# A change to a kernel

A Trainium2 kernel in raw Bass. Each change is traced through the code before it is run; then its result is given, and at the end why.

## The kernel

This version passes the check below. Parts that the changes do not touch are left out, as marked.

~~~python
from contextlib import ExitStack
import concourse.bass as bass
from concourse import mybir
import numpy as np
F32, F32R, I32 = mybir.dt.float32, mybir.dt.float32r, mybir.dt.int32
ALU, ACT, AX = mybir.AluOpType, mybir.ActivationFunctionType, mybir.AxisListType
P = 128
NB, T, D = 8, 512, 512
KC = D // P
TPB = T // P
NT = NB * TPB
NPAIR = NB // 2
NS, TOPK = 64, 8
DQ, DH = D // 4, D // 2
HC = DH // P
GC = 3 * KC
REACH = 16.0
DEV = 128.0
WIN = 34
UNI, WS = WIN, WIN + 2
WG = 3
NG = -(-NB // WG)
WP = WG * WS
MASKED = 1.0e9
EPS = 1e-5
VECS = (("b1", HC), ("bih", GC), ("bhh", GC), ("bq", 1), ("bk", 1), ("ln_g", KC), ("ln_b", KC), ("bvp", KC))
SLOTS = NB * NS
LAG_BATCH = 2
LAG_TOPK, LAG_SI = LAG_BATCH * TPB, LAG_BATCH * TPB + 1
BIAS_STEP, GATES_STEP, GATES_A = KC, KC, 4
def is_int(v):
    return isinstance(v, int)
def live(v, lo=0, hi=NT):
    return not is_int(v) or lo <= v < hi
def wait(eng, sem, value):
    if not is_int(value) or value > 0:
        eng.wait_ge(sem, value)
def wait_apart(eng, sem, value, aside):
    wait(eng, sem, value)
    if not is_int(value):
        eng.sem_inc(aside, 1)
def program(nc, d):
# ... lines 43 to 45 left out
    cursor = {}
    def region(name, start):
        cursor[name] = start
    def place(name, shape, dt, where):
        size = int(np.prod(shape[1:])) * 4
        at = cursor[where]
        cursor[where] = -(-(at + size) // 32) * 32
        return nc.alloc_sbuf_tensor_at(name, shape, dt, offset=at)
    region("x", base)
    X = place("X", [P, NT * D], F32, "x")
# ... lines 56 to 60 left out
    WhhT = place("WhhT", [P, KC, 3 * D], F32, "early_x")
# ... lines 62 to 69 left out
    WihT = place("WihT", [P, KC, 3 * D], F32, "b1")
    Wv = place("Wv", [P, KC, D], F32, "b1")
    Wq = place("Wq", [P, KC, DQ], F32, "b1")
    Wk = place("Wk", [P, KC, DQ], F32, "b1")
    bvr = place("bvr", [1, D], F32, "b1")
    blockmask = place("blockmask", [P, P], F32, "b1")
    a2_start = max(cursor["a1"], cursor["b1"])
    region("a2", a2_start)
# ... lines 78 to 90 left out
    hT_hi = place("hT_hi", [P, KC, P], F32R, "a2")
    hT_lo = place("hT_lo", [P, KC, P], F32R, "a2")
    hn = place("hn", [P, D], F32, "a2")
    xin = place("xin", [P, TPB, D], F32, "a2")
    th = place("th", [P, D], F32, "a2")
    xh = place("xh", [P, D], F32, "a2")
    xs = place("xs", [P, D], F32, "a2")
    h1T = place("h1T", [P, HC, T], F32, "a2")
    region("early2", cursor["a2"] - HC * T * 4)
    persist_start = cursor["a2"]
    region("b2", a2_start)
    SnT = place("SnT", [P, KC, SLOTS], F32, "b2")
    gr = place("gr", [P, 2, SLOTS], F32, "b2")
    gz = place("gz", [P, 2, SLOTS], F32, "b2")
    gn = place("gn", [P, 2, SLOTS], F32, "b2")
    gd = place("gd", [P, 2, SLOTS], F32, "b2")
    qT = place("qT", [P, SLOTS], F32, "b2")
    kT = place("kT", [P, SLOTS], F32, "b2")
    V = place("V", [P, NPAIR, D], F32, "b2")
    sc = place("sc", [P, NPAIR, P], F32, "b2")
    at = place("at", [P, NPAIR, P], F32, "b2")
    atT = place("atT", [P, NPAIR, P], F32, "b2")
    yn = place("yn", [P, 2, D], F32, "b2")
    ynT = place("ynT", [P, 2, KC, P], F32, "b2")
    SV = place("SV", [P, NPAIR, D], F32, "b2")
    stage = place("stage", [P, 4, P], F32, "b2")
    nmax4, asum4, arec4 = (place(n, [P, NPAIR], F32, "b2") for n in ("nmax4", "asum4", "arec4"))
    stb, mrb, veb = (place(n, [P, w], F32, "b2") for n, w in (("stb", 6), ("mrb", 2), ("veb", 1)))
    assert cursor["b2"] <= persist_start
    region("keep", persist_start)
    alT = place("alT", [P, NPAIR * TPB, P], F32, "keep")
    siT = place("siT", [P, KC, SLOTS], F32, "keep")
    ghT = place("ghT", [P, GC, NS], F32, "keep")
    Wp = place("Wp", [P, KC, D], F32, "keep")
    ident = place("ident", [P, P], F32, "keep")
    ones = place("ones", [P, P], F32, "keep")
    A2 = place("A2", [P, TPB, 2 * NS], F32, "keep")
    slotT = place("slotT", [P, KC, NS], F32, "keep")
# ... lines 129 to 132 left out
    bpr = rows[32:33, :]
    def small(name, cols, dt=F32, rows=P):
        return place(name, [rows, cols], dt, "keep")
# ... lines 136 to 148 left out
    b1, bih, bhh, bq, bk, lng, lnb, bvp = (vecs[:, a:a + n] for a, (_, n) in zip(starts, VECS))
    def early(name, cols, dt=F32, rows=P):
        return place(name, [rows, cols], dt, "early2")
# ... lines 152 to 169 left out
    BANK = 512
    psum = ctx.enter_context(nc.psum_tensor("psum", [P, 8 * BANK], F32))
    banks = [psum[:, i * BANK:(i + 1) * BANK] for i in range(8)]
    trH, trX, OA, OB, H0, H1, LG, SI = banks
    HB = (H0, H1)
    HALF = D // 2
    SC = BANK - HALF - WS
    OUT = psum[:, 3 * BANK - HALF:3 * BANK + HALF]
    ALC, ATC = TPB * NS, TPB * NS + P
    def tile_x(t):
        return X[:, bass.ds(t * D, D)]
    sems = {}
    def S(name):
        if name not in sems:
            sems[name] = ctx.enter_context(nc.semaphore("s_" + name))
        return sems[name]
    def bc(ap, n, axis):
        shape = list(ap.shape)
        return ap.unsqueeze(axis).broadcast_to(shape[:axis] + [n] + shape[axis:])
    def mm3(pe, out, w_hi, w_lo, m_hi, m_lo, start, stop):
        pe.matmul(out, w_hi, m_hi, start=start, stop=False)
        pe.matmul(out, w_lo, m_hi, start=False, stop=False)
        return pe.matmul(out, w_hi, m_lo, start=False, stop=stop)
    x_v = d["x"].rearrange("(t p) n -> p t n", p=P)
    o_v = d["out"].rearrange("(t p) n -> p t n", p=P)
    def chunks(name, lo=0, n=KC):
        return d[name][lo * P:(lo + n) * P, :].rearrange("(c p) n -> p c n", p=P)
    block = ctx.enter_context(nc.Block())
    @block.sync
    def _(sp):
        for dst, src in ((win[:, :], d["win"]), (winrow[:, :], d["winrow"]), (leni[:, :], d["len"])):
# ... lines 201 to 228 left out
        def ahead(it):
            for j in range(TPB):
                sp.wait_ge(S("x2"), TPB * (it - 1) + j + 1)
                sp.dma_start(xin[:, j:j + 1, :], x_v[:, bass.ds(TPB * it + j, 1), :]).then_inc(S(f"x_in{j}"), 16)
        with sp.Fori(1, NB) as it:
            ahead(it)
        sp.wait_ge(S("cx"), NT)
        for j in range(GC // KC):
            sp.dma_start(WihT[:, :, j * D:(j + 1) * D], chunks("WihT")[:, :, j * D:(j + 1) * D]).then_inc(S(f"in_wih{j}"), 16)
        sp.dma_start(Wq[:, :, :], chunks("wq")).then_inc(S("in_qk"), 16)
        sp.dma_start(Wk[:, :, :], chunks("wk")).then_inc(S("in_qk"), 16)
        sp.dma_start(Wv[:, :, :], chunks("wv")).then_inc(S("in_v"), 16)
        sp.dma_start(bvr[:, :], d["bv"]).then_inc(S("in_v"), 16)
        sp.dma_start(blockmask[:, :], d["blockmask"]).then_inc(S("in_mask"), 16)
        with sp.Fori(0, NPAIR) as g:
            for i in range(2 * TPB):
# ... lines 245 to 249 left out
    def _(pool):
# ... lines 251 to 266 left out
        def keys(b):
            at = bass.ds(b * WS, WS)
            pool.tensor_copy(GW_hi[:, :, 0:WS], G_hi[:, :, at]).then_inc(S("keys"), 1)
            pool.tensor_copy(GW_lo[:, :, 0:WS], G_lo[:, :, at]).then_inc(S("keys"), 1)
# ... lines 271 to 283 left out
        def step(it, j):
            s = TPB * it + j
            r = s - 1
            if live(r):
                wait_apart(pool, S("th"), r + 1, S("aside_pool"))
                pool.tensor_tensor(tile_x(r), xin[:, (j - 1) % TPB, :], th[:, :], ALU.add).then_inc(S("x2"), 1)
            if live(s + 2):
                scalars1(s + 2)
            if live(r):
                wait_apart(pool, S("ag2"), r + 1, S("aside_pool"))
                pool.tensor_scalar(ve2[:, :], mr2[:, 1:2], EPS, None, ALU.add).then_inc(S("ve2"), 1)
                pool.wait_ge(S("ve2"), r + 1)
                pool.tensor_tensor(mr2[:, 1:2], ve2[:, :], neghalf[:, :], ALU.pow).then_inc(S("rs2"), 1)
                pool.wait_ge(S("rs2"), r + 1)
                pool.tensor_copy(mr2all[:, bass.ds(2 * r, 2)], mr2[:, :]).then_inc(S("mr2all"), 1)
            if live(s + 2):
                norm1(s + 2, (j + 2) % TPB)
            if j == TPB - 1 and live(it + 1, 0, NB):
                wait_apart(pool, S("sc"), s + 1, S("aside_pool"))
                keys(it + 1)
# ... lines 304 to 315 left out
            step(NB - 1 + j // TPB, j % TPB)
        for c in range(KC):
            pool.wait_ge(S("gn"), c + 1)
            pool.wait_ge(S("snt"), c - 1) if c > 1 else None
            pool.tensor_tensor(gd[:, c % 2, :].rearrange("p (b s) -> p b s", b=NB), bc(slotT[:, c, :], NB, 1),
                               gn[:, c % 2, :].rearrange("p (b s) -> p b s", b=NB), ALU.subtract).then_inc(S("gd"), 1)
        for g in range(NPAIR):
            pool.wait_ge(S("agb"), g + 1)
            pool.tensor_scalar(veb[:, :], mrb[:, 1:2], EPS, None, ALU.add).then_inc(S("veb"), 1)
            pool.wait_ge(S("veb"), g + 1)
            pool.tensor_tensor(mrb[:, 1:2], veb[:, :], neghalf[:, :], ALU.pow).then_inc(S("rsb"), 1)
        pool.wait_ge(S("half"), 2)
        pool.wait_ge(S("te"), NT)
        pool.wait_ge(S("sv"), NPAIR)
        def alpha_tiles(g):
            for i in range(2 * TPB):
                wait_apart(pool, S("oc"), 2 * TPB * g + i - 3, S("aside_pool"))
                par, q = i // TPB, i % TPB
                pool.tensor_tensor(stage[:, i % 4:i % 4 + 1, :], alT[:, bass.ds(TPB * g + q, 1), :],
                                   bc(half[:, par:par + 1].broadcast_to([P, P]), 1, 1), ALU.mult).then_inc(S("stage"), 1)
# ... lines 336 to 339 left out
    def _(v):
        count = {}
        def link(ins, name):
            count[name] = count.get(name, 0) + 1
            ins.then_inc(S(name), 1)
            v.wait_ge(S(name), count[name])
# ... lines 346 to 432 left out
        v.wait_ge(S("hb_mm"), 1)
        v.tensor_tensor(hb[:, :], banks[7][:, 0:HC], b1, ALU.add).then_inc(S("hb"), 1)
        g3 = lambda a: a.rearrange("p (j s) -> p j s", s=NS)
        def extras(s):
            if s == BIAS_STEP + 1:
                v.wait_ge(S("bp_mm"), 1)
                v.tensor_tensor(bpr, H1[32:33, :], bpr, ALU.add).then_inc(S("bp"), 1)
            if s == GATES_STEP + GATES_A:
                v.wait_ge(S("gh_mm"), GATES_A)
                v.tensor_tensor(ghT[:, 0:8, :], g3(SI[:, :]), bc(brz[:, 0:8], NS, 2), ALU.add).then_inc(S("gh"), 1)
            if s == GATES_STEP + GATES_A + 1:
                v.wait_ge(S("gh_mm"), GATES_A + 1)
                link(v.tensor_tensor(ghT[:, 8:12, :], g3(SI[:, 0:256]), bc(brz[:, 8:12], NS, 2), ALU.add), "rt")
                v.tensor_scalar(ghT[:, 8:12, :], ghT[:, 8:12, :], 0.5, None, ALU.mult).then_inc(S("gh"), 1)
# ... lines 447 to 522 left out
                v.tensor_scalar(A2[:, j, bass.ds(par * NS, NS)], kept[:, :], krec[:, :], None, ALU.mult).then_inc(S("a2"), 1)
# ... lines 524 to 533 left out
        for it in range(NB - 1, NB + 3):
            for j in range(TPB):
                step(it, j)
        b3 = lambda a: a.rearrange("p (b s) -> p b s", b=NB)
        for c in range(KC):
            w = c % 2
            v.wait_ge(S("gi"), 3 * c + 1)
            v.tensor_tensor(b3(gr[:, w, :]), b3(banks[3 * w][:, :]), bc(ghT[:, c, :], NB, 1), ALU.add).then_inc(S("gr_in"), 1)
            v.wait_ge(S("gi"), 3 * c + 2)
            v.tensor_tensor(b3(gz[:, w, :]), b3(banks[3 * w + 1][:, :]), bc(ghT[:, KC + c, :], NB, 1),
                            ALU.add).then_inc(S("gz_in"), 1)
            v.wait_ge(S("gr"), c + 1)
            wait(v, S("snt"), c - 1)
            v.scalar_tensor_tensor(b3(gn[:, w, :]), b3(gr[:, w, :]), 1.0, bc(ghT[:, 2 * KC + c, :], NB, 1),
                                   ALU.add, ALU.mult).then_inc(S("rhn"), 1)
            v.wait_ge(S("rhn"), c + 1)
            v.wait_ge(S("gi"), 3 * c + 3)
            v.tensor_tensor(gn[:, w, :], banks[3 * w + 2][:, :], gn[:, w, :], ALU.add).then_inc(S("gn_in"), 1)
            v.wait_ge(S("gz"), c + 1)
            v.wait_ge(S("gd"), c + 1)
            v.scalar_tensor_tensor(gz[:, w, :], gz[:, w, :], 1.0, gd[:, w, :], ALU.add, ALU.mult).then_inc(S("zd"), 1)
            v.wait_ge(S("zd"), c + 1)
            v.scalar_tensor_tensor(SnT[:, c, :], gz[:, w, :], 0.5, gn[:, w, :], ALU.mult, ALU.add).then_inc(S("snt"), 1)
        s3 = lambda a: a.rearrange("p (g n) -> p g n", g=NPAIR)
        v.wait_ge(S("in_mask"), 16)
        v.wait_ge(S("ss"), 1)
        link(v.scalar_tensor_tensor(sc[:, :, :], s3(banks[2][:, :]), float(DQ) ** -0.5, bc(blockmask[:, :], NPAIR, 1),
                                    ALU.mult, ALU.add), "sa")
        v.tensor_reduce(nmax4[:, :], sc[:, :, :], AX.X, ALU.max, negate=True).then_inc(S("smx"), 1)
        v.wait_ge(S("sex"), NPAIR)
        link(v.reciprocal(arec4[:, :], asum4[:, :]), "sa")
        v.tensor_tensor(at[:, :, :], at[:, :, :], bc(arec4[:, :], P, 2), ALU.mult).then_inc(S("satt"), 1)
        v.wait_ge(S("satT"), 1)
        v.tensor_copy(atT[:, :, :], s3(banks[3][:, :])).then_inc(S("atT"), 1)
        for g in range(NPAIR):
            yb = banks[4 + g]
            v.wait_ge(S("y"), g + 1)
            v.bn_stats(stb[:, :], yb[:, :]).then_inc(S("stb"), 1)
            v.wait_ge(S("stb"), g + 1)
            v.bn_aggr(mrb[:, :], stb[:, :]).then_inc(S("agb"), 1)
            v.wait_ge(S("rsb"), g + 1)
            wait(v, S("ytr"), g - 1)
            v.tensor_scalar(yn[:, g % 2, :], yb[:, :], mrb[:, 0:1], mrb[:, 1:2], ALU.subtract, ALU.mult).then_inc(S("yn"), 1)
            v.wait_ge(S("yn"), g + 1)
        with v.Fori(0, NPAIR) as g:
            for i in range(2 * TPB):
                t = 2 * TPB * g + i
                v.wait_ge(S("oc"), t + 1)
                v.tensor_tensor(tile_x(t), tile_x(t), banks[i % 4][:, :], ALU.add).then_inc(S("o"), 1)
    @block.scalar
    def _(act):
        for dst, src in ((slotT[:, :, :], chunks("slotT")), (w2_raw[:, :, :], chunks("w2", 0, HC)),
# ... lines 586 to 588 left out
        act.wait_ge(S("dist"), 2)
        act.activation(gw[0:WP, :], wcl[0:WP, :], ACT.Exp, scale=-1.0 / DEV).then_inc(S("gw"), 1)
        act.activation(gall[:, :], gall[:, :], ACT.Exp, scale=-1.0 / DEV).then_inc(S("gexp"), 1)
        act.wait_ge(S("gexp"), 1)
        act.mul(gall[:, :], gall[:, :], 1.0 / T).then_inc(S("gall"), 1)
        def high_h(t):
            act.wait_ge(S("t1"), t + 1)
            act.copy(hT_hi[:, :, :], trH[:, :].rearrange("p (c n) -> p c n", c=KC)).then_inc(S("hh"), 1)
        def step(it, j):
            s = TPB * it + j
            par_x = (it if j >= 2 else it + 1) % 2
            k, m = s - LAG_TOPK, s - LAG_SI
            if j == 3 and live(it - 1, 0, NB):
                b = it - 1
                for o in range(HC):
                    act.wait_ge(S("w1"), HC * b + o + 1)
                    wait(act, S("lg"), b)
                    act.activation(h1T[:, o, :], HB[o][:, :], ACT.Gelu, bias=hb[:, o:o + 1]).then_inc(S("ge"), 1)
            if live(s):
# ... lines 608 to 645 left out
        for it in range(NB - 1, NB + 3):
            for j in range(TPB):
                step(it, j)
        for c in range(KC):
            w = c % 2
            act.wait_ge(S("gr_in"), c + 1)
            act.activation(gr[:, w, :], gr[:, w, :], ACT.Tanh, scale=0.5).then_inc(S("gr"), 1)
            act.wait_ge(S("gz_in"), c + 1)
            act.activation(gz[:, w, :], gz[:, w, :], ACT.Tanh, scale=0.5).then_inc(S("gz"), 1)
            act.wait_ge(S("gn_in"), c + 1)
            act.activation(gn[:, w, :], gn[:, w, :], ACT.Tanh, bias=bih[:, 2 * KC + c:2 * KC + c + 1]).then_inc(S("gn"), 1)
        for n, (dst, bias) in enumerate(((qT, bq), (kT, bk))):
            act.wait_ge(S("qk"), n + 1)
            act.activation(dst[:, :], banks[n][:, :], ACT.Identity, bias=bias[:, :]).then_inc(S("qkT"), 1)
        act.wait_ge(S("smx"), 1)
        for g in range(NPAIR):
            act.activation(at[:, g, :], sc[:, g, :], ACT.Exp, bias=nmax4[:, g:g + 1],
                           accum_out=asum4[:, g:g + 1]).then_inc(S("sex"), 1)
        for g in range(NPAIR):
            act.wait_ge(S("v"), g + 1)
            act.copy(V[:, g, :], banks[4 + g][:, :]).then_inc(S("vs"), 1)
        act.wait_ge(S("in_misc"), 16 * 6)
        for g in range(NPAIR):
            act.wait_ge(S("ytr"), g + 1)
            for c in range(KC):
                act.activation(ynT[:, g % 2, c, :], banks[g % 2][:, c * P:(c + 1) * P], ACT.Identity,
                               bias=lnb[:, c:c + 1], scale=lng[:, c:c + 1]).then_inc(S("ynT"), 1)
            act.wait_ge(S("sv_mm"), g + 1)
            act.copy(SV[:, g, :], banks[2 + g % 2][:, :]).then_inc(S("sv"), 1)
    @block.tensor
    def _(pe):
        def transpose_h(t):
            pe.wait_ge(S("h"), t + 1)
            wait(pe, S("hl"), t)
            for c in range(KC):
                last = pe.transpose(trH[:, c * P:(c + 1) * P], hn[:, c * P:(c + 1) * P], ident[:, :])
            last.then_inc(S("t1"), 1)
# ... lines 683 to 727 left out
        def extras(s, late):
            if s < KC:
                if s == 0 and not late:
                    pe.wait_ge(S("in_wo"), 16)
                    pe.wait_ge(S("in_wvp"), 16)
                    pe.wait_ge(S("ew"), 2 * NG)
                wait(pe, S("wp"), s - 1)
                half_k = KC // 2
                for k in range(half_k * late, half_k * (late + 1)):
                    last = pe.matmul(HB[s % 2], WvpT[:, k, s * P:(s + 1) * P], Wo[:, k, :], start=k == 0, stop=k == KC - 1)
                if late:
                    last.then_inc(S("wp_mm"), 1)
            if s == BIAS_STEP and late:
                pe.wait_ge(S("wp"), KC)
                for k in range(KC):
                    last = pe.matmul(H1[32:33, :], bvp[:, k:k + 1], Wo[:, k, :], start=k == 0, stop=k == KC - 1)
                last.then_inc(S("bp_mm"), 1)
            if GATES_STEP <= s <= GATES_STEP + GATES_A and late:
                i = s - GATES_STEP
                if i == 0:
                    pe.wait_ge(S("in_whh"), 16)
                n = 2 * KC // GATES_A if i < GATES_A else KC
                if i == GATES_A:
                    pe.wait_ge(S("gh"), 1)
                for g in range(n):
                    j = (i * n if i < GATES_A else 2 * KC) + g
                    at = j * NS % BANK
                    for k in range(KC):
                        last = pe.matmul(SI[:, at:at + NS], WhhT[:, k, j * P:(j + 1) * P], slotT[:, k, :],
                                         start=k == 0, stop=k == KC - 1)
                last.then_inc(S("gh_mm"), 1)
        def slot_sums(it, j):
            m = TPB * it + j - LAG_SI
            q = (j - 1) % TPB
            b = it - 3 if j == 0 else it - 2
# ... lines 763 to 773 left out
        def step(it, j):
# ... lines 775 to 796 left out
                transpose_h(s + 1)
            if is_int(s):
                extras(s, 0)
            if j in (1, 2) and live(it - 1, 0, NB):
                b, o = it - 1, j - 1
                par = (it + 1) % 2
                pe.wait_ge(S("xl"), TPB * (b + 1))
                wait(pe, S("ge"), HC * (b - 1) + o + 1)
                for c in range(KC):
                    last = mm3(pe, HB[o][:, :], w1_hi[:, c, o * P:(o + 1) * P], w1_lo[:, c, o * P:(o + 1) * P],
# ... lines 807 to 856 left out
        for it in range(NB - 1, NB + 3):
            for j in range(TPB):
                step(it, j)
        pe.wait_ge(S("siv"), NB)
        pe.wait_ge(S("te"), NT)
        for c in range(KC):
            for gate in range(3):
                bank = banks[3 * (c % 2) + gate]
                pe.wait_ge(S(f"in_wih{gate}"), 16)
                if c > 1:
                    pe.wait_ge(S(("gr_in", "gz_in", "gn_in")[gate]), c - 1)
                for k in range(KC):
                    last = pe.matmul(bank[:, :], WihT[:, k, (gate * KC + c) * P:(gate * KC + c + 1) * P], siT[:, k, :],
                                     start=k == 0, stop=k == KC - 1)
                last.then_inc(S("gi"), 1)
        pe.wait_ge(S("snt"), KC)
        pe.wait_ge(S("in_qk"), 32)
        for n, W in enumerate((Wq, Wk)):
            for k in range(KC):
                last = pe.matmul(banks[n][:, :], W[:, k, :], SnT[:, k, :], start=k == 0, stop=k == KC - 1)
            last.then_inc(S("qk"), 1)
        pe.wait_ge(S("in_v"), 32)
        for g in range(NPAIR):
            pe.matmul(banks[4 + g][:, :], ones[0:1, :], bvr[:, :], start=True, stop=False)
            for k in range(KC):
                last = pe.matmul(banks[4 + g][:, :], SnT[:, k, g * P:(g + 1) * P], Wv[:, k, :], start=False, stop=k == KC - 1)
            last.then_inc(S("v"), 1)
            if g == 0:
                pe.wait_ge(S("qkT"), 2)
                for n in range(NPAIR):
                    last = pe.matmul(banks[2][:, n * P:(n + 1) * P], qT[:, n * P:(n + 1) * P], kT[:, n * P:(n + 1) * P],
                                     start=True, stop=True)
                last.then_inc(S("ss"), 1)
        pe.wait_ge(S("satt"), 1)
        for g in range(NPAIR):
            last = pe.transpose(banks[3][:, g * P:(g + 1) * P], at[:, g, :], ident[:, :])
        last.then_inc(S("satT"), 1)
        pe.wait_ge(S("atT"), 1)
        def y_of(g):
            pe.wait_ge(S("vs"), g + 1)
            yb = banks[4 + g]
            pe.matmul(yb[:, :], atT[:, g, :], V[:, g, :], start=True, stop=True)
            for c in range(KC):
                last = pe.matmul(yb[:, c * P:(c + 1) * P], SnT[:, c, g * P:(g + 1) * P], ident[:, :],
                                 start=False, stop=c == KC - 1, skip_group_check=True)
            last.then_inc(S("y"), 1)
        def values_of(g):
            pe.wait_ge(S("yn"), g + 1)
            if g > 1:
                pe.wait_ge(S("ynT"), KC * (g - 1))
            for c in range(KC):
                last = pe.transpose(banks[g % 2][:, c * P:(c + 1) * P], yn[:, g % 2, c * P:(c + 1) * P], ident[:, :])
            last.then_inc(S("ytr"), 1)
            pe.wait_ge(S("ynT"), KC * (g + 1))
            if g > 1:
                pe.wait_ge(S("sv"), g - 1)
            out = banks[2 + g % 2]
            pe.matmul(out[:, :], ones[32:33, :], bpr, start=True, stop=False)
            for c in range(KC):
                last = pe.matmul(out[:, :], ynT[:, g % 2, c, :], Wp[:, c, :], start=False, stop=c == KC - 1)
            last.then_inc(S("sv_mm"), 1)
        y_of(0)
        y_of(1)
        for g in range(NPAIR):
            if g + 2 < NPAIR:
                y_of(g + 2)
            values_of(g)
        pe.wait_ge(S("sv"), NPAIR)
        def out_tiles(g):
            for i in range(2 * TPB):
                t = 2 * TPB * g + i
                pe.wait_ge(S("stage"), t + 1)
                wait(pe, S("o"), t - 3)
                pe.matmul(banks[i % 4][:, :], stage[:, i % 4, :], SV[:, bass.ds(g, 1), :],
                          start=True, stop=True).then_inc(S("oc"), 1)
        out_tiles(0)
        with pe.Fori(1, NPAIR) as g:
            out_tiles(g)
    ctx.close()
def kernel(x, ctx_1024, condB_pt, _lenS2, L0_xcond_W_a, L0_xcond_W_c, L0_ffn_slot_init, L0_ffn_w1, L0_ffn_b1,
# ... lines 937 to 943 left out
    def columns(a):
        return _np.asarray(a).reshape(-1, P).T
    def row(a):
        return _np.asarray(a).reshape(1, -1)
    def turned(a):
        return _np.asarray(a).T
# ... lines 950 to 954 left out
    data = {
        "x": _np.asarray(x).reshape(NB * T, D), "enc": _np.asarray(ctx_1024).reshape(NB * T, D),
        "len": row(_lenS2),
        "WaT": turned(L0_xcond_W_a), "WcT": turned(L0_xcond_W_c),
        "slotT": turned(L0_ffn_slot_init), "w1": L0_ffn_w1, "w2": L0_ffn_w2, "b2": row(L0_ffn_b2),
        "tau": row(L0_ffn_tau), "WihT": turned(L0_ffn_Wih), "WhhT": turned(L0_ffn_Whh), "wq": L0_ffn_wq,
        "wk": L0_ffn_wk, "wv": L0_ffn_wv, "bv": row(L0_ffn_bv), "WvpT": turned(L0_ffn_wvp), "wo": L0_ffn_wo,
        "bo": row(L0_ffn_bo),
        "vecs": _np.concatenate([columns(a) for a in (L0_ffn_b1, L0_ffn_bih, L0_ffn_bhh, L0_ffn_bq, L0_ffn_bk,
# ... lines 964 to 971 left out
    for name, a in data.items():
        a = _np.ascontiguousarray(a)
        arrays["in_" + name] = a
        d[name] = nc.dram_tensor("in_" + name, a.shape, _mybir.dt.from_np(a.dtype), kind="ExternalInput").ap()
    d["out"] = nc.dram_tensor("out_0", (NB * T, D), _mybir.dt.float32, kind="ExternalOutput").ap()
# ... lines 977 to 980 left out
~~~

## The check

Each version is built for the chip and then run in the instruction-level simulator with its race detector on. The run must end, and the outputs must be finite and agree with the reference within bounds. A version can fail by a data race, a semaphore race, a deadlock, NaN or inf, wrong values, a read of memory that it has not written, or a refusal by the build. The simulator fills memory that was never written with NaN and refuses most reads of bytes that still belong to an earlier tile. The race detector takes semaphore waits and drains, with what follows from them, as order. Queue order serves between TensorE's matmuls and transposes, except in the row-tile case below; on another engine it does not order a compute instruction's write after an earlier compute instruction's read, whatever the distance. It also counts as data races, when nothing orders them, two engines on one PSUM bank and 32-partition quadrant, reads included; two matmuls from different row tiles of one tiling mode into one bank and quadrant; and two Pool instructions in which different Q7 cores both read or both write the same 16 partitions, the cores being counted from each operand's start partition. A wait on an engine's compute instruction covers its earlier compute instructions. Most reads of SBUF or PSUM bytes last written under another tensor's name are refused, padding included.

## Change 1, to the kernel above

~~~diff
--- before.py
+++ after.py
@@ -28,6 +28,12 @@
 LAG_BATCH = 2
 LAG_TOPK, LAG_SI = LAG_BATCH * TPB, LAG_BATCH * TPB + 1
 BIAS_STEP, GATES_STEP, GATES_A = KC, KC, 4
+EB = NB - 2
+EP, EN, LN = EB // 2, EB * NS, (NB - EB) * NS
+EARLY_AT = [NT + 1 + 2 * (i // 3) + (i % 3) // 2 for i in range(GC)]
+RZ_AT = [EARLY_AT[3 * c + 1] + 1 for c in range(KC)]
+N_AT = [max(EARLY_AT[3 * c + 2], RZ_AT[c]) + 1 for c in range(KC)]
+NEW_AT = [n + 1 for n in N_AT]
 def is_int(v):
     return isinstance(v, int)
 def live(v, lo=0, hi=NT):
@@ -71,7 +77,7 @@
     Wv = place("Wv", [P, KC, D], F32, "b1")
     Wq = place("Wq", [P, KC, DQ], F32, "b1")
     Wk = place("Wk", [P, KC, DQ], F32, "b1")
-    bvr = place("bvr", [1, D], F32, "b1")
+    bvr = place("bvr", [P, D], F32, "b1")
     blockmask = place("blockmask", [P, P], F32, "b1")
     a2_start = max(cursor["a1"], cursor["b1"])
     region("a2", a2_start)
@@ -91,6 +97,7 @@
     hT_hi = place("hT_hi", [P, KC, P], F32R, "a2")
     hT_lo = place("hT_lo", [P, KC, P], F32R, "a2")
     hn = place("hn", [P, D], F32, "a2")
+    xin_start = cursor["a2"]
     xin = place("xin", [P, TPB, D], F32, "a2")
     th = place("th", [P, D], F32, "a2")
     xh = place("xh", [P, D], F32, "a2")
@@ -100,22 +107,24 @@
     persist_start = cursor["a2"]
     region("b2", a2_start)
     SnT = place("SnT", [P, KC, SLOTS], F32, "b2")
+    V = place("V", [P, NPAIR, D], F32, "b2")
     gr = place("gr", [P, 2, SLOTS], F32, "b2")
     gz = place("gz", [P, 2, SLOTS], F32, "b2")
-    gn = place("gn", [P, 2, SLOTS], F32, "b2")
-    gd = place("gd", [P, 2, SLOTS], F32, "b2")
     qT = place("qT", [P, SLOTS], F32, "b2")
     kT = place("kT", [P, SLOTS], F32, "b2")
-    V = place("V", [P, NPAIR, D], F32, "b2")
     sc = place("sc", [P, NPAIR, P], F32, "b2")
     at = place("at", [P, NPAIR, P], F32, "b2")
     atT = place("atT", [P, NPAIR, P], F32, "b2")
     yn = place("yn", [P, 2, D], F32, "b2")
+    stage = place("stage", [P, 4, P], F32, "b2")
     ynT = place("ynT", [P, 2, KC, P], F32, "b2")
-    SV = place("SV", [P, NPAIR, D], F32, "b2")
-    stage = place("stage", [P, 4, P], F32, "b2")
     nmax4, asum4, arec4 = (place(n, [P, NPAIR], F32, "b2") for n in ("nmax4", "asum4", "arec4"))
     stb, mrb, veb = (place(n, [P, w], F32, "b2") for n, w in (("stb", 6), ("mrb", 2), ("veb", 1)))
+    assert cursor["b2"] <= xin_start
+    region("b2", xin_start)
+    gn = place("gn", [P, 2, SLOTS], F32, "b2")
+    gd = place("gd", [P, 2, SLOTS], F32, "b2")
+    SV = place("SV", [P, NPAIR, D], F32, "b2")
     assert cursor["b2"] <= persist_start
     region("keep", persist_start)
     alT = place("alT", [P, NPAIR * TPB, P], F32, "keep")
@@ -172,6 +181,9 @@
     banks = [psum[:, i * BANK:(i + 1) * BANK] for i in range(8)]
     trH, trX, OA, OB, H0, H1, LG, SI = banks
     HB = (H0, H1)
+    CB = (OA, H0, H1, SI)
+    RING = (trH, OA, OB, trX)
+    LATE, YB, VB = (H0, H1, SI), (H1, SI), (OB, LG)
     HALF = D // 2
     SC = BANK - HALF - WS
     OUT = psum[:, 3 * BANK - HALF:3 * BANK + HALF]
@@ -186,6 +198,8 @@
     def bc(ap, n, axis):
         shape = list(ap.shape)
         return ap.unsqueeze(axis).broadcast_to(shape[:axis] + [n] + shape[axis:])
+    def late(buf):
+        return buf[:, 0, :].rearrange("p (c b s) -> p c b s", c=KC, s=NS)
     def mm3(pe, out, w_hi, w_lo, m_hi, m_lo, start, stop):
         pe.matmul(out, w_hi, m_hi, start=start, stop=False)
         pe.matmul(out, w_lo, m_hi, start=False, stop=False)
@@ -233,12 +247,13 @@
         with sp.Fori(1, NB) as it:
             ahead(it)
         sp.wait_ge(S("cx"), NT)
-        for j in range(GC // KC):
-            sp.dma_start(WihT[:, :, j * D:(j + 1) * D], chunks("WihT")[:, :, j * D:(j + 1) * D]).then_inc(S(f"in_wih{j}"), 16)
+        for c in range(KC):
+            part = slice(3 * c * P, 3 * (c + 1) * P)
+            sp.dma_start(WihT[:, :, part], chunks("WihT")[:, :, part]).then_inc(S(f"in_wih{c}"), 16)
         sp.dma_start(Wq[:, :, :], chunks("wq")).then_inc(S("in_qk"), 16)
         sp.dma_start(Wk[:, :, :], chunks("wk")).then_inc(S("in_qk"), 16)
         sp.dma_start(Wv[:, :, :], chunks("wv")).then_inc(S("in_v"), 16)
-        sp.dma_start(bvr[:, :], d["bv"]).then_inc(S("in_v"), 16)
+        sp.dma_start(bvr[:, :], d["bv"].broadcast_to([P, D])).then_inc(S("in_v"), 16)
         sp.dma_start(blockmask[:, :], d["blockmask"]).then_inc(S("in_mask"), 16)
         with sp.Fori(0, NPAIR) as g:
             for i in range(2 * TPB):
@@ -316,9 +331,13 @@
             step(NB - 1 + j // TPB, j % TPB)
         for c in range(KC):
             pool.wait_ge(S("gn"), c + 1)
-            pool.wait_ge(S("snt"), c - 1) if c > 1 else None
-            pool.tensor_tensor(gd[:, c % 2, :].rearrange("p (b s) -> p b s", b=NB), bc(slotT[:, c, :], NB, 1),
-                               gn[:, c % 2, :].rearrange("p (b s) -> p b s", b=NB), ALU.subtract).then_inc(S("gd"), 1)
+            wait(pool, S("snt"), c - 1)
+            pool.tensor_tensor(gd[:, c % 2, 0:EN].rearrange("p (b s) -> p b s", s=NS), bc(slotT[:, c, :], EB, 1),
+                               gn[:, c % 2, 0:EN].rearrange("p (b s) -> p b s", s=NS), ALU.subtract).then_inc(S("gd"), 1)
+        pool.wait_ge(S("gn"), 2 * KC)
+        pool.wait_ge(S("snt"), KC)
+        for b in range(NB - EB):
+            pool.tensor_tensor(late(gd)[:, :, b, :], slotT[:, :, :], late(gn)[:, :, b, :], ALU.subtract).then_inc(S("gd"), 1)
         for g in range(NPAIR):
             pool.wait_ge(S("agb"), g + 1)
             pool.tensor_scalar(veb[:, :], mrb[:, 1:2], EPS, None, ALU.add).then_inc(S("veb"), 1)
@@ -326,7 +345,6 @@
             pool.tensor_tensor(mrb[:, 1:2], veb[:, :], neghalf[:, :], ALU.pow).then_inc(S("rsb"), 1)
         pool.wait_ge(S("half"), 2)
         pool.wait_ge(S("te"), NT)
-        pool.wait_ge(S("sv"), NPAIR)
         def alpha_tiles(g):
             for i in range(2 * TPB):
                 wait_apart(pool, S("oc"), 2 * TPB * g + i - 3, S("aside_pool"))
@@ -433,7 +451,34 @@
         v.wait_ge(S("hb_mm"), 1)
         v.tensor_tensor(hb[:, :], banks[7][:, 0:HC], b1, ALU.add).then_inc(S("hb"), 1)
         g3 = lambda a: a.rearrange("p (j s) -> p j s", s=NS)
+        b3 = lambda a: a.rearrange("p (b s) -> p b s", s=NS)
+        def early_slots(s):
+            if s in RZ_AT:
+                c = RZ_AT.index(s)
+                w = c % 2
+                for gate, (dst, name) in enumerate(((gr, "gr_in"), (gz, "gz_in"))):
+                    v.wait_ge(S("gi"), 3 * c + gate + 1)
+                    v.tensor_tensor(b3(dst[:, w, 0:EN]), b3(RING[(3 * c + gate) % 4][:, 0:EN]),
+                                    bc(ghT[:, gate * KC + c, :], EB, 1), ALU.add).then_inc(S(name), 1)
+            if s in N_AT:
+                c = N_AT.index(s)
+                w = c % 2
+                v.wait_ge(S("gr"), c + 1)
+                v.scalar_tensor_tensor(b3(gn[:, w, 0:EN]), b3(gr[:, w, 0:EN]), 1.0, bc(ghT[:, 2 * KC + c, :], EB, 1),
+                                       ALU.add, ALU.mult).then_inc(S("rhn"), 1)
+                v.wait_ge(S("rhn"), c + 1)
+                v.wait_ge(S("gi"), 3 * c + 3)
+                v.tensor_tensor(gn[:, w, 0:EN], RING[(3 * c + 2) % 4][:, 0:EN], gn[:, w, 0:EN], ALU.add).then_inc(S("gn_in"), 1)
+            if s in NEW_AT:
+                c = NEW_AT.index(s)
+                w = c % 2
+                v.wait_ge(S("gz"), c + 1)
+                v.wait_ge(S("gd"), c + 1)
+                v.scalar_tensor_tensor(gz[:, w, 0:EN], gz[:, w, 0:EN], 1.0, gd[:, w, 0:EN], ALU.add, ALU.mult).then_inc(S("zd"), 1)
+                v.wait_ge(S("zd"), c + 1)
+                v.scalar_tensor_tensor(SnT[:, c, 0:EN], gz[:, w, 0:EN], 0.5, gn[:, w, 0:EN], ALU.mult, ALU.add).then_inc(S("snt"), 1)
         def extras(s):
+            early_slots(s)
             if s == BIAS_STEP + 1:
                 v.wait_ge(S("bp_mm"), 1)
                 v.tensor_tensor(bpr, H1[32:33, :], bpr, ALU.add).then_inc(S("bp"), 1)
@@ -534,52 +579,74 @@
         for it in range(NB - 1, NB + 3):
             for j in range(TPB):
                 step(it, j)
-        b3 = lambda a: a.rearrange("p (b s) -> p b s", b=NB)
-        for c in range(KC):
-            w = c % 2
-            v.wait_ge(S("gi"), 3 * c + 1)
-            v.tensor_tensor(b3(gr[:, w, :]), b3(banks[3 * w][:, :]), bc(ghT[:, c, :], NB, 1), ALU.add).then_inc(S("gr_in"), 1)
-            v.wait_ge(S("gi"), 3 * c + 2)
-            v.tensor_tensor(b3(gz[:, w, :]), b3(banks[3 * w + 1][:, :]), bc(ghT[:, KC + c, :], NB, 1),
-                            ALU.add).then_inc(S("gz_in"), 1)
-            v.wait_ge(S("gr"), c + 1)
-            wait(v, S("snt"), c - 1)
-            v.scalar_tensor_tensor(b3(gn[:, w, :]), b3(gr[:, w, :]), 1.0, bc(ghT[:, 2 * KC + c, :], NB, 1),
+        l4 = lambda a: a.rearrange("p (c b s) -> p c b s", c=KC, s=NS)
+        for gate, (dst, name) in enumerate(((gr, "gr_in"), (gz, "gz_in"))):
+            v.wait_ge(S("gi_late"), gate + 1)
+            v.wait_ge(S("snt"), KC)
+            for b in range(NB - EB):
+                v.tensor_tensor(late(dst)[:, :, b, :], l4(LATE[gate])[:, :, b, :], ghT[:, gate * KC:(gate + 1) * KC, :],
+                                ALU.add).then_inc(S(name), 1)
+        v.wait_ge(S("gr"), KC + 1)
+        for b in range(NB - EB):
+            v.scalar_tensor_tensor(late(gn)[:, :, b, :], late(gr)[:, :, b, :], 1.0, ghT[:, 2 * KC:3 * KC, :],
                                    ALU.add, ALU.mult).then_inc(S("rhn"), 1)
-            v.wait_ge(S("rhn"), c + 1)
-            v.wait_ge(S("gi"), 3 * c + 3)
-            v.tensor_tensor(gn[:, w, :], banks[3 * w + 2][:, :], gn[:, w, :], ALU.add).then_inc(S("gn_in"), 1)
-            v.wait_ge(S("gz"), c + 1)
-            v.wait_ge(S("gd"), c + 1)
-            v.scalar_tensor_tensor(gz[:, w, :], gz[:, w, :], 1.0, gd[:, w, :], ALU.add, ALU.mult).then_inc(S("zd"), 1)
-            v.wait_ge(S("zd"), c + 1)
-            v.scalar_tensor_tensor(SnT[:, c, :], gz[:, w, :], 0.5, gn[:, w, :], ALU.mult, ALU.add).then_inc(S("snt"), 1)
-        s3 = lambda a: a.rearrange("p (g n) -> p g n", g=NPAIR)
+        v.wait_ge(S("rhn"), KC + NB - EB)
+        v.wait_ge(S("gi_late"), 3)
+        v.tensor_tensor(gn[:, 0, :], LATE[2], gn[:, 0, :], ALU.add).then_inc(S("gn_in"), 1)
         v.wait_ge(S("in_mask"), 16)
-        v.wait_ge(S("ss"), 1)
-        link(v.scalar_tensor_tensor(sc[:, :, :], s3(banks[2][:, :]), float(DQ) ** -0.5, bc(blockmask[:, :], NPAIR, 1),
-                                    ALU.mult, ALU.add), "sa")
-        v.tensor_reduce(nmax4[:, :], sc[:, :, :], AX.X, ALU.max, negate=True).then_inc(S("smx"), 1)
-        v.wait_ge(S("sex"), NPAIR)
-        link(v.reciprocal(arec4[:, :], asum4[:, :]), "sa")
-        v.tensor_tensor(at[:, :, :], at[:, :, :], bc(arec4[:, :], P, 2), ALU.mult).then_inc(S("satt"), 1)
-        v.wait_ge(S("satT"), 1)
-        v.tensor_copy(atT[:, :, :], s3(banks[3][:, :])).then_inc(S("atT"), 1)
-        for g in range(NPAIR):
-            yb = banks[4 + g]
+        v.wait_ge(S("in_v"), 32)
+        def scores(lo, hi, n):
+            v.wait_ge(S("ss"), n)
+            v.scalar_tensor_tensor(sc[:, lo:hi, :], s3(banks[2])[:, lo:hi, :], float(DQ) ** -0.5,
+                                   bc(blockmask[:, :], hi - lo, 1), ALU.mult, ALU.add).then_inc(S("sc4"), 1)
+            v.wait_ge(S("sc4"), n)
+            v.tensor_reduce(nmax4[:, lo:hi], sc[:, lo:hi, :], AX.X, ALU.max, negate=True).then_inc(S("smx"), 1)
+        def weights(lo, hi, n):
+            v.wait_ge(S("sex"), hi)
+            v.reciprocal(arec4[:, lo:hi], asum4[:, lo:hi]).then_inc(S("arec"), 1)
+            v.wait_ge(S("arec"), n)
+            v.tensor_tensor(at[:, lo:hi, :], at[:, lo:hi, :], bc(arec4[:, lo:hi], P, 2), ALU.mult).then_inc(S("satt"), 1)
+        def weights_turned(lo, hi, n):
+            v.wait_ge(S("satT"), n)
+            v.tensor_copy(atT[:, lo:hi, :], s3(banks[4])[:, lo:hi, :]).then_inc(S("atT"), 1)
+        def values(g):
+            v.wait_ge(S("v"), g + 1)
+            v.tensor_tensor(V[:, g, :], VB[g % 2], bvr[:, :], ALU.add).then_inc(S("vs"), 1)
+        def norm_y(g):
+            yb = YB[g % 2]
             v.wait_ge(S("y"), g + 1)
-            v.bn_stats(stb[:, :], yb[:, :]).then_inc(S("stb"), 1)
+            v.bn_stats(stb[:, :], yb).then_inc(S("stb"), 1)
             v.wait_ge(S("stb"), g + 1)
             v.bn_aggr(mrb[:, :], stb[:, :]).then_inc(S("agb"), 1)
             v.wait_ge(S("rsb"), g + 1)
             wait(v, S("ytr"), g - 1)
-            v.tensor_scalar(yn[:, g % 2, :], yb[:, :], mrb[:, 0:1], mrb[:, 1:2], ALU.subtract, ALU.mult).then_inc(S("yn"), 1)
+            v.tensor_scalar(yn[:, g % 2, :], yb, mrb[:, 0:1], mrb[:, 1:2], ALU.subtract, ALU.mult).then_inc(S("yn"), 1)
             v.wait_ge(S("yn"), g + 1)
+        s3 = lambda a: a.rearrange("p (g n) -> p g n", g=NPAIR)
+        scores(0, EP, 1)
+        v.wait_ge(S("gz"), KC + 1)
+        v.wait_ge(S("gd"), KC + NB - EB)
+        link(v.scalar_tensor_tensor(gz[:, 0, :], gz[:, 0, :], 1.0, gd[:, 0, :], ALU.add, ALU.mult), "zl")
+        v.scalar_tensor_tensor(SnT[:, :, EN:], gz[:, 0, :].rearrange("p (c n) -> p c n", c=KC), 0.5,
+                               gn[:, 0, :].rearrange("p (c n) -> p c n", c=KC), ALU.mult, ALU.add).then_inc(S("snt"), 1)
+        weights(0, EP, 1)
+        values(0)
+        values(1)
+        weights_turned(0, EP, 1)
+        values(2)
+        scores(EP, NPAIR, 2)
+        norm_y(0)
+        weights(EP, NPAIR, 2)
+        norm_y(1)
+        values(3)
+        weights_turned(EP, NPAIR, 2)
+        norm_y(2)
+        norm_y(3)
         with v.Fori(0, NPAIR) as g:
             for i in range(2 * TPB):
                 t = 2 * TPB * g + i
                 v.wait_ge(S("oc"), t + 1)
-                v.tensor_tensor(tile_x(t), tile_x(t), banks[i % 4][:, :], ALU.add).then_inc(S("o"), 1)
+                v.tensor_tensor(tile_x(t), tile_x(t), CB[i % 4], ALU.add).then_inc(S("o"), 1)
     @block.scalar
     def _(act):
         for dst, src in ((slotT[:, :, :], chunks("slotT")), (w2_raw[:, :, :], chunks("w2", 0, HC)),
@@ -591,6 +658,17 @@
         act.activation(gall[:, :], gall[:, :], ACT.Exp, scale=-1.0 / DEV).then_inc(S("gexp"), 1)
         act.wait_ge(S("gexp"), 1)
         act.mul(gall[:, :], gall[:, :], 1.0 / T).then_inc(S("gall"), 1)
+        def early_slots(s):
+            if s in RZ_AT:
+                c = RZ_AT.index(s)
+                for buf, name in ((gr, "gr"), (gz, "gz")):
+                    act.wait_ge(S(name + "_in"), c + 1)
+                    act.activation(buf[:, c % 2, 0:EN], buf[:, c % 2, 0:EN], ACT.Tanh, scale=0.5).then_inc(S(name), 1)
+            if s in N_AT:
+                c = N_AT.index(s)
+                act.wait_ge(S("gn_in"), c + 1)
+                act.activation(gn[:, c % 2, 0:EN], gn[:, c % 2, 0:EN], ACT.Tanh,
+                               bias=bih[:, 2 * KC + c:2 * KC + c + 1]).then_inc(S("gn"), 1)
         def high_h(t):
             act.wait_ge(S("t1"), t + 1)
             act.copy(hT_hi[:, :, :], trH[:, :].rearrange("p (c n) -> p c n", c=KC)).then_inc(S("hh"), 1)
@@ -598,6 +676,8 @@
             s = TPB * it + j
             par_x = (it if j >= 2 else it + 1) % 2
             k, m = s - LAG_TOPK, s - LAG_SI
+            if is_int(s):
+                early_slots(s)
             if j == 3 and live(it - 1, 0, NB):
                 b = it - 1
                 for o in range(HC):
@@ -646,32 +726,44 @@
         for it in range(NB - 1, NB + 3):
             for j in range(TPB):
                 step(it, j)
+        def query_key(lo, hi, n):
+            for i, (dst, bias) in enumerate(((qT, bq), (kT, bk))):
+                act.wait_ge(S("qk"), n + i + 1)
+                act.activation(dst[:, lo:hi], banks[i][:, lo:hi], ACT.Identity, bias=bias[:, :]).then_inc(S("qkT"), 1)
+        def exps(lo, hi, n):
+            act.wait_ge(S("smx"), n)
+            for g in range(lo, hi):
+                act.activation(at[:, g, :], sc[:, g, :], ACT.Exp, bias=nmax4[:, g:g + 1],
+                               accum_out=asum4[:, g:g + 1]).then_inc(S("sex"), 1)
+        query_key(0, EN, 0)
+        for buf, name in ((gr, "gr"), (gz, "gz")):
+            act.wait_ge(S(name + "_in"), KC + NB - EB)
+            act.activation(buf[:, 0, :], buf[:, 0, :], ACT.Tanh, scale=0.5).then_inc(S(name), 1)
+        act.wait_ge(S("gn_in"), KC + 1)
         for c in range(KC):
-            w = c % 2
-            act.wait_ge(S("gr_in"), c + 1)
-            act.activation(gr[:, w, :], gr[:, w, :], ACT.Tanh, scale=0.5).then_inc(S("gr"), 1)
-            act.wait_ge(S("gz_in"), c + 1)
-            act.activation(gz[:, w, :], gz[:, w, :], ACT.Tanh, scale=0.5).then_inc(S("gz"), 1)
-            act.wait_ge(S("gn_in"), c + 1)
-            act.activation(gn[:, w, :], gn[:, w, :], ACT.Tanh, bias=bih[:, 2 * KC + c:2 * KC + c + 1]).then_inc(S("gn"), 1)
-        for n, (dst, bias) in enumerate(((qT, bq), (kT, bk))):
-            act.wait_ge(S("qk"), n + 1)
-            act.activation(dst[:, :], banks[n][:, :], ACT.Identity, bias=bias[:, :]).then_inc(S("qkT"), 1)
-        act.wait_ge(S("smx"), 1)
-        for g in range(NPAIR):
-            act.activation(at[:, g, :], sc[:, g, :], ACT.Exp, bias=nmax4[:, g:g + 1],
-                           accum_out=asum4[:, g:g + 1]).then_inc(S("sex"), 1)
-        for g in range(NPAIR):
-            act.wait_ge(S("v"), g + 1)
-            act.copy(V[:, g, :], banks[4 + g][:, :]).then_inc(S("vs"), 1)
+            act.activation(gn[:, 0, c * LN:(c + 1) * LN], gn[:, 0, c * LN:(c + 1) * LN], ACT.Tanh,
+                           bias=bih[:, 2 * KC + c:2 * KC + c + 1]).then_inc(S("gn"), 1)
+        exps(0, EP, 1)
+        query_key(EN, SLOTS, 2)
         act.wait_ge(S("in_misc"), 16 * 6)
-        for g in range(NPAIR):
+        def turned_y(g):
             act.wait_ge(S("ytr"), g + 1)
+            wait(act, S("sv_mm"), g - 1)
             for c in range(KC):
                 act.activation(ynT[:, g % 2, c, :], banks[g % 2][:, c * P:(c + 1) * P], ACT.Identity,
                                bias=lnb[:, c:c + 1], scale=lng[:, c:c + 1]).then_inc(S("ynT"), 1)
+        def slot_values(g):
             act.wait_ge(S("sv_mm"), g + 1)
-            act.copy(SV[:, g, :], banks[2 + g % 2][:, :]).then_inc(S("sv"), 1)
+            act.copy(SV[:, g, :], VB[g % 2]).then_inc(S("sv"), 1)
+        exps(EP, NPAIR, 2)
+        turned_y(0)
+        turned_y(1)
+        slot_values(0)
+        turned_y(2)
+        slot_values(1)
+        turned_y(3)
+        slot_values(2)
+        slot_values(3)
     @block.tensor
     def _(pe):
         def transpose_h(t):
@@ -756,6 +848,20 @@
                         last = pe.matmul(SI[:, at:at + NS], WhhT[:, k, j * P:(j + 1) * P], slotT[:, k, :],
                                          start=k == 0, stop=k == KC - 1)
                 last.then_inc(S("gh_mm"), 1)
+        def early_gates(s):
+            for i in range(GC):
+                if EARLY_AT[i] == s:
+                    c = i // 3
+                    pe.wait_ge(S(f"in_wih{c}"), 16)
+                    if i == 0:
+                        pe.wait_ge(S("siv"), EB)
+                        pe.wait_ge(S("xl"), NT)
+                    if i >= 4:
+                        pe.wait_ge(S(("gr_in", "gz_in", "gn_in")[(i - 4) % 3]), (i - 4) // 3 + 1)
+                    for k in range(KC):
+                        last = pe.matmul(RING[i % 4][:, 0:EN], WihT[:, k, i * P:(i + 1) * P], siT[:, k, 0:EN],
+                                         start=k == 0, stop=k == KC - 1)
+                    last.then_inc(S("gi"), 1)
         def slot_sums(it, j):
             m = TPB * it + j - LAG_SI
             q = (j - 1) % TPB
@@ -797,6 +903,7 @@
                 transpose_h(s + 1)
             if is_int(s):
                 extras(s, 0)
+                early_gates(s)
             if j in (1, 2) and live(it - 1, 0, NB):
                 b, o = it - 1, j - 1
                 par = (it + 1) % 2
@@ -857,77 +964,98 @@
         for it in range(NB - 1, NB + 3):
             for j in range(TPB):
                 step(it, j)
-        pe.wait_ge(S("siv"), NB)
-        pe.wait_ge(S("te"), NT)
-        for c in range(KC):
-            for gate in range(3):
-                bank = banks[3 * (c % 2) + gate]
-                pe.wait_ge(S(f"in_wih{gate}"), 16)
-                if c > 1:
-                    pe.wait_ge(S(("gr_in", "gz_in", "gn_in")[gate]), c - 1)
+        def query_key(lo, hi):
+            for n, W in enumerate((Wq, Wk)):
                 for k in range(KC):
-                    last = pe.matmul(bank[:, :], WihT[:, k, (gate * KC + c) * P:(gate * KC + c + 1) * P], siT[:, k, :],
-                                     start=k == 0, stop=k == KC - 1)
-                last.then_inc(S("gi"), 1)
-        pe.wait_ge(S("snt"), KC)
-        pe.wait_ge(S("in_qk"), 32)
-        for n, W in enumerate((Wq, Wk)):
+                    last = pe.matmul(banks[n][:, lo:hi], W[:, k, :], SnT[:, k, lo:hi], start=k == 0, stop=k == KC - 1)
+                last.then_inc(S("qk"), 1)
+        def scores(lo, hi):
+            for g in range(lo, hi):
+                at_g = slice(g * P, (g + 1) * P)
+                last = pe.matmul(banks[2][:, at_g], qT[:, at_g], kT[:, at_g], start=True, stop=True)
+            last.then_inc(S("ss"), 1)
+        def values(g):
+            if g > 1:
+                pe.wait_ge(S("vs"), g - 1)
             for k in range(KC):
-                last = pe.matmul(banks[n][:, :], W[:, k, :], SnT[:, k, :], start=k == 0, stop=k == KC - 1)
-            last.then_inc(S("qk"), 1)
-        pe.wait_ge(S("in_v"), 32)
-        for g in range(NPAIR):
-            pe.matmul(banks[4 + g][:, :], ones[0:1, :], bvr[:, :], start=True, stop=False)
-            for k in range(KC):
-                last = pe.matmul(banks[4 + g][:, :], SnT[:, k, g * P:(g + 1) * P], Wv[:, k, :], start=False, stop=k == KC - 1)
+                last = pe.matmul(VB[g % 2], SnT[:, k, g * P:(g + 1) * P], Wv[:, k, :], start=k == 0, stop=k == KC - 1)
             last.then_inc(S("v"), 1)
-            if g == 0:
-                pe.wait_ge(S("qkT"), 2)
-                for n in range(NPAIR):
-                    last = pe.matmul(banks[2][:, n * P:(n + 1) * P], qT[:, n * P:(n + 1) * P], kT[:, n * P:(n + 1) * P],
-                                     start=True, stop=True)
-                last.then_inc(S("ss"), 1)
-        pe.wait_ge(S("satt"), 1)
-        for g in range(NPAIR):
-            last = pe.transpose(banks[3][:, g * P:(g + 1) * P], at[:, g, :], ident[:, :])
-        last.then_inc(S("satT"), 1)
-        pe.wait_ge(S("atT"), 1)
+        def weights_turned(lo, hi, n):
+            pe.wait_ge(S("satt"), n)
+            for g in range(lo, hi):
+                last = pe.transpose(banks[4][:, g * P:(g + 1) * P], at[:, g, :], ident[:, :])
+            last.then_inc(S("satT"), 1)
         def y_of(g):
+            pe.wait_ge(S("atT"), 1 + g // EP)
             pe.wait_ge(S("vs"), g + 1)
-            yb = banks[4 + g]
-            pe.matmul(yb[:, :], atT[:, g, :], V[:, g, :], start=True, stop=True)
+            if g > 1:
+                pe.wait_ge(S("yn"), g - 1)
+            yb = YB[g % 2]
+            pe.matmul(yb, atT[:, g, :], V[:, g, :], start=True, stop=True)
             for c in range(KC):
                 last = pe.matmul(yb[:, c * P:(c + 1) * P], SnT[:, c, g * P:(g + 1) * P], ident[:, :],
                                  start=False, stop=c == KC - 1, skip_group_check=True)
             last.then_inc(S("y"), 1)
-        def values_of(g):
+        def y_turned(g):
             pe.wait_ge(S("yn"), g + 1)
             if g > 1:
                 pe.wait_ge(S("ynT"), KC * (g - 1))
             for c in range(KC):
                 last = pe.transpose(banks[g % 2][:, c * P:(c + 1) * P], yn[:, g % 2, c * P:(c + 1) * P], ident[:, :])
             last.then_inc(S("ytr"), 1)
+        def values_of(g):
             pe.wait_ge(S("ynT"), KC * (g + 1))
             if g > 1:
                 pe.wait_ge(S("sv"), g - 1)
-            out = banks[2 + g % 2]
-            pe.matmul(out[:, :], ones[32:33, :], bpr, start=True, stop=False)
+            out = VB[g % 2]
+            pe.matmul(out, ones[32:33, :], bpr, start=True, stop=False)
             for c in range(KC):
-                last = pe.matmul(out[:, :], ynT[:, g % 2, c, :], Wp[:, c, :], start=False, stop=c == KC - 1)
+                last = pe.matmul(out, ynT[:, g % 2, c, :], Wp[:, c, :], start=False, stop=c == KC - 1)
             last.then_inc(S("sv_mm"), 1)
+        pe.wait_ge(S("snt"), KC)
+        pe.wait_ge(S("in_qk"), 32)
+        query_key(0, EN)
+        pe.wait_ge(S("siv"), NB)
+        for gate in range(3):
+            for c in range(KC):
+                for k in range(KC):
+                    last = pe.matmul(LATE[gate][:, c * LN:(c + 1) * LN], WihT[:, k, (3 * c + gate) * P:(3 * c + gate + 1) * P],
+                                     siT[:, k, EN:], start=k == 0, stop=k == KC - 1)
+            last.then_inc(S("gi_late"), 1)
+        pe.wait_ge(S("qkT"), 2)
+        pe.wait_ge(S("te"), NT)
+        scores(0, EP)
+        pe.wait_ge(S("in_v"), 32)
+        for g in range(EP):
+            values(g)
+        weights_turned(0, EP, 1)
+        pe.wait_ge(S("snt"), KC + 1)
+        query_key(EN, SLOTS)
         y_of(0)
+        pe.wait_ge(S("qkT"), 4)
+        scores(EP, NPAIR)
         y_of(1)
-        for g in range(NPAIR):
-            if g + 2 < NPAIR:
-                y_of(g + 2)
-            values_of(g)
-        pe.wait_ge(S("sv"), NPAIR)
+        values(3)
+        y_turned(0)
+        y_of(2)
+        weights_turned(EP, NPAIR, 2)
+        y_turned(1)
+        pe.wait_ge(S("vs"), NPAIR)
+        values_of(0)
+        y_of(3)
+        y_turned(2)
+        values_of(1)
+        y_turned(3)
+        values_of(2)
+        values_of(3)
         def out_tiles(g):
             for i in range(2 * TPB):
                 t = 2 * TPB * g + i
+                if i == 0:
+                    pe.wait_ge(S("sv"), g + 1)
                 pe.wait_ge(S("stage"), t + 1)
                 wait(pe, S("o"), t - 3)
-                pe.matmul(banks[i % 4][:, :], stage[:, i % 4, :], SV[:, bass.ds(g, 1), :],
+                pe.matmul(CB[i % 4], stage[:, i % 4, :], SV[:, bass.ds(g, 1), :],
                           start=True, stop=True).then_inc(S("oc"), 1)
         out_tiles(0)
         with pe.Fori(1, NPAIR) as g:
@@ -957,7 +1085,7 @@
         "len": row(_lenS2),
         "WaT": turned(L0_xcond_W_a), "WcT": turned(L0_xcond_W_c),
         "slotT": turned(L0_ffn_slot_init), "w1": L0_ffn_w1, "w2": L0_ffn_w2, "b2": row(L0_ffn_b2),
-        "tau": row(L0_ffn_tau), "WihT": turned(L0_ffn_Wih), "WhhT": turned(L0_ffn_Whh), "wq": L0_ffn_wq,
+        "tau": row(L0_ffn_tau), "WihT": turned(_np.asarray(L0_ffn_Wih).reshape(3, KC, P, D).transpose(1, 0, 2, 3).reshape(3 * D, D)), "WhhT": turned(L0_ffn_Whh), "wq": L0_ffn_wq,
         "wk": L0_ffn_wk, "wv": L0_ffn_wv, "bv": row(L0_ffn_bv), "WvpT": turned(L0_ffn_wvp), "wo": L0_ffn_wo,
         "bo": row(L0_ffn_bo),
         "vecs": _np.concatenate([columns(a) for a in (L0_ffn_b1, L0_ffn_bih, L0_ffn_bhh, L0_ffn_bq, L0_ffn_bk,
~~~

### Trace

1. Hunks in order.
- Constants: EB=6, EP=3, EN=384, LN=128, and step tables EARLY_AT, RZ_AT, N_AT, NEW_AT.
- `bvr` becomes [P, D]. `xin_start` is recorded. In b2, V and stage move, and gn, gd, SV go to `xin_start`.
- Bank tuples: CB=2,4,5,7; RING=0,2,3,1; LATE=4,5,7; YB=5,7; VB=3,6. Helper `late`.
- Sync: WihT in four column parts (in_wih0..3); bv broadcast.
- Pool: gd for six batches per c, then two late ones; the `sv` wait goes.
- Vector: `early_slots` inside `extras`, a late part, a new attention order, output through CB.
- Scalar: `early_slots`, late tanh, split query/key, exps and SV.
- Tensor: `early_gates`, late gates, reordered attention; `out_tiles` waits sv≥g+1.
- Host: Wih rows permuted.

2. Step tables. EARLY_AT = 33,33,34,35,35,36,37,37,38,39,39,40. RZ_AT = 34,36,38,40; N_AT = 35,37,39,41; NEW_AT = 36,38,40,42. The unrolled loop covers s = 28..43, so every entry is met once with an integer s.

3. Weight order. The host reshapes to (3, KC, P, D) and swaps the first two axes, so column block 3c+gate holds gate `gate` of chunk c. `early_gates` reads block i=3c+gate, the late part reads `(3 * c + gate) * P`, and part c of the DMA covers blocks 3c..3c+2, matching `in_wih{c}`. The late matmuls need no new wait, since PE has waited all four. Indexing agrees.

4. Space. `place` counts only shape[1:], so `bvr` stays 2048 bytes. The first b2 part is SnT 0..8192, V ..16384, gr ..20480, gz ..24576, qT to atT ..34816, yn ..38912, stage ..40960, ynT ..45056, then small items. From xin_start, gn and gd take 8192 bytes and SV 8192, ending at 16384, while xin, th, xh, xs and h1T take 18432, so the second assert holds. The first assert depends on the a2 tensors left out.

5. Do early writes hit live a2 bytes? gn and gd cover exactly xin's 8192 bytes. The last xin read is Pool's x2 for r=31. PE waits `xl` ≥ NT before gate 0; tile 31's transposed x follows x2, and gn is written after gi, so the chain closes. h1T begins 14336 past xin_start, outside gn and gd; SV reaches it only after attention. What lies under SnT, gr and gz is left out. The batch-7 w1 matmuls at s=33 and 34 read a parity-1 copy (par=(8+1)%2=1), and they are issued after gates 0 and 1, so gr and gz must miss that copy. The move of V to 8192..16384 puts gr and gz at 16384..24576, consistent with two-parity buffers of 8192 bytes per parity, but the printed lines do not prove it.

6. PE at s=33: can `siv` ≥ 6 or `xl` ≥ 32 hang? At j=1 the w1 code directly after `early_gates` waits `S("xl"), TPB * (b + 1)` = 32, so that wait adds no new dependency. Batch 5's last slot sum belongs to s=32 (b = it-3 at j=0); the siv producer is left out.

7. Ring reuse. i=4 waits gr_in≥1 (Vector s=34), i=5 gz_in≥1, i=6 gn_in≥1 (s=35), i=7 gr_in≥2 (s=36), i=11 at s=40 gz_in≥3 (s=38). Each waits on the reader of gate i-4 in the same bank, from an earlier step, so neither a bank conflict nor a cycle arises. For first uses, the tile-31 outputs in banks 2 and 3 feed th, x2 and then xl, and trH precedes them.

8. Same-engine write after read on Vector; the old `wait(v, S("snt"), c - 1)` is gone. Chunk 2 rewrites gn[:,0] at s=39 after snt 1 read it at s=36. gz[:,0] is rewritten at s=38: in `early_gates` PE's gate 7 waits gr_in≥2, which precedes snt 1 within s=36, so that wait alone does not cover it. However, at s=37 Vector waits `S("rhn"), c + 1` = 2, set by its own instruction after snt 1. Chunk 3 repeats this with rhn 3 at s=39. gd's reuse waits snt≥c-1 on Pool. Ordered.

9. Scalar against Vector within one step: Scalar at s=34 begins with gr_in≥1, from Vector's `extras(34)`. If Vector waited, ahead of `extras`, on Scalar work of step 34, both would stop. Vector's call position and those waits are left out (step). Gelu at s=35 follows gn_in 1, which needs Scalar's gr 1 from s=34 and gates from PE ≤ 34; no printed cycle.

10. Late counts. gr_in and gz_in reach 4+2=6, the value Scalar waits. gr reaches 5 and rhn 6, as Vector waits. gn_in reaches 5. gn gains 4, giving Pool's 2*KC=8; gd reaches 6. `late` splits 512 into 4×2×64, with 128 columns per c as PE wrote. Vector waits snt≥4 before reusing buffers, and Pool does too. snt 5 then releases PE.

11. PE banks after the loop. Banks 0 and 1 go to query/key after snt≥4, beyond every ring read. Banks 4, 5, 7 follow siv≥8, after the gelu reads. LG waits for te≥NT. Bank 4 is reused for transposes after satt 1, which follows Vector's late gate reads. H1 and SI become y banks after vs≥1, later on Vector than gn_in. Query/key columns 384..512 are written after qkT≥2, so Scalar no longer reads those banks; their reuse by `y_turned` follows qkT≥4.

12. Handshake order. Vector: values 0, 1, weights_turned, values 2, scores 2, norm_y 0, weights 2, norm_y 1, values 3, turned 2, norm_y 2, 3. PE issues values 2 after vs≥1 and values 3 after vs≥2; y 0 and ss 2 precede `y_turned(0)`; satt 2 needs Scalar's fourth exp, whose smx 2 follows ss 2. `y_of(2)` waits yn≥1, `y_of(3)` yn≥2 and atT≥2. `values_of(2)` needs ynT≥12 and sv≥1; Scalar's order gives turned 0, 1, slot 0, turned 2, slot 1, turned 3. No cycle.

13. Output. Pool's removed `sv` wait guarded no bytes that stage touches now: stage is disjoint from SV and ynT and is written after agb≥4. PE waits sv≥g+1 before reading SV[g]. CB avoids banks 3 and 6, which Scalar may still read. Banks 2, 4, 5, 7 are free after yn≥4, waited in `y_turned(3)`.

14. Operands. V = bank + bvr has one PSUM input. gd stays SBUF-only on Pool, which the Trainium skill (PSUM — Partial Sum Buffer) requires. Vector waits in_v≥32 before reading bvr. `s3` is assigned before `scores` is first called.

15. Weighing. No printed line yields a fault. The riskiest access is Vector's gz rewrite at s=38, closed by the rhn≥2 wait at s=37. Residual risk is Scalar's step-start waits and the unseen a2 layout. The forecast is a pass.

Verdict before the run: it passes the check (chance of passing: 73 in 100).

### Result

The version passed the check.

## Why change 1 passed

A near version failed with a data race:

~~~text
PsumBankConflict: PSUM bank conflict (core 0): Activation READ(psum) and the earlier PE WRITE(psum) both use PSUM bank 3, partitions 0-31, and nothing orders them: the earlier instruction is PE instruction #1912 and engine Activation is only synchronized with PE instructions through #1903.
Prior Instruction I-4911 :  PE Matmult wait:S[s_stage]>=4 out=[dt.float32@psum_set+1536:[[4096, 128], [1, 512]]] in=[dt.float32@SV_105_set:[[2048, 128], [1, 512]], dt.float32@stage_95_set+384:[[512, 128], [1, 128]]] start_tensor_calc=True stop_tensor_calc=True tile_size=(128, 128) tile_position=(0, 0)  update:S[s_oc]++1
[cut]
~~~

From that version to this one:

~~~diff
--- before.py
+++ after.py
@@ -182,4 +182,5 @@
     trH, trX, OA, OB, H0, H1, LG, SI = banks
     HB = (H0, H1)
+    CB = (OA, H0, H1, SI)
     RING = (trH, OA, OB, trX)
     LATE, YB, VB = (H0, H1, SI), (H1, SI), (OB, LG)
@@ -646,5 +647,5 @@
                 t = 2 * TPB * g + i
                 v.wait_ge(S("oc"), t + 1)
-                v.tensor_tensor(tile_x(t), tile_x(t), banks[i % 4][:, :], ALU.add).then_inc(S("o"), 1)
+                v.tensor_tensor(tile_x(t), tile_x(t), CB[i % 4], ALU.add).then_inc(S("o"), 1)
     @block.scalar
     def _(act):
@@ -1051,7 +1052,9 @@
             for i in range(2 * TPB):
                 t = 2 * TPB * g + i
+                if i == 0:
+                    pe.wait_ge(S("sv"), g + 1)
                 pe.wait_ge(S("stage"), t + 1)
                 wait(pe, S("o"), t - 3)
-                pe.matmul(banks[i % 4][:, :], stage[:, i % 4, :], SV[:, bass.ds(g, 1), :],
+                pe.matmul(CB[i % 4], stage[:, i % 4, :], SV[:, bass.ds(g, 1), :],
                           start=True, stop=True).then_inc(S("oc"), 1)
         out_tiles(0)
~~~

The easiest place to break is the hand-over from the last slot values to the output tiles. The old `pe.wait_ge(S("sv"), NPAIR)` before `out_tiles(0)` is gone, and so is Pool's `sv` wait ahead of the stage tiles, so output matmuls may start while Scalar still runs `slot_values(2)` and `slot_values(3)`, which read `VB` = `(OB, LG)`, banks 3 and 6. PE's last waits before the tiles give only yn≥4, ynT≥16 and sv≥2.

The near version wrote `banks[i % 4]`. Its message names an output matmul (wait `s_stage` ≥ 4, so i=3) on bank 3, PE #1912, against an Activation read synchronized through #1903. Counting one instruction per matmul, #1903 fits the end of `values_of(2)`: five matmuls of `values_of(3)` are 1904 to 1908 and the tiles 1909 to 1912. The reader is then likely `slot_values(2)`.

Here `CB = (OA, H0, H1, SI)` sends the tiles to banks 2, 4, 5, 7, whose last readers are Vector instructions up to `norm_y(3)`, covered by the yn≥4 wait in `y_turned(3)`. The added `sv` ≥ g+1 wait protects the bytes of SV[2] and SV[3]; for g=0 and 1 earlier waits imply it.

The deciding rule, two engines on one bank and quadrant unordered, is in the message and in the Trainium skill's PSUM page.

On a chip. No chip run of this version is shown, and a pass in the simulator leaves that open.

The trace in hindsight. The forecast was right. Step 13 decided it: "CB avoids banks 3 and 6, which Scalar may still read", with yn≥4 for the other four banks and sv≥g+1 for SV. Step 15 ranked the gz rewrite as riskiest; the rhn≥2 wait does order it, but the near run broke at the output banks.

Steps 4, 5, 6 and 9 leaned on left-out lines: the a2 layout, the parity copy under gr and gz, the siv producer, and Vector's place for `extras`. The pass settles these for the simulator only: the first assert held, no early write hit live bytes, and no cycle formed.

To carry over. When a wait for all results is relaxed to one per group, list the PSUM banks that the other engine may still be reading, and check that the next writer's banks avoid them or that a later wait covers those reads.
